# A change to a kernel

A Trainium2 kernel in Tile for eight cores. Each change is traced through the code before it is run; then its result is given, and at the end why.

## The inputs

From the reference program:

~~~python
kernel_name = 'mk_adj_ffn_d1_adj_r2_b35186'
~~~

The reference program's inputs, by name, type and shape, before any split over the cores:

~~~text
x: bfloat16 [10000, 128]
adj: bfloat16 [10000, 10000]
L0_gnn_item_feat: bfloat16 [10000, 128]
L0_gnn_W_item: bfloat16 [128, 128]
L0_gnn_b_item: bfloat16 [128]
L0_gnn_W_user: bfloat16 [128, 128]
L0_gnn_b_user: bfloat16 [128]
L0_ffn_Wg: bfloat16 [128, 8]
L0_ffn_bg: bfloat16 [8]
L0_ffn_bias: bfloat16 [8]
L0_ffn_W1: bfloat16 [8, 128, 256]
L0_ffn_b1: bfloat16 [8, 256]
L0_ffn_W2: bfloat16 [8, 256, 128]
L0_ffn_b2: bfloat16 [8, 128]
~~~

## The kernel

This version passes the check below.

~~~python
from contextlib import ExitStack
import concourse.tile as tile
from concourse import bass, mybir
from concourse.expressions import smax
from concourse.libnrt import CoreAddress, get_dma_mask_from_physical, logical_to_physical_core_id
BF = mybir.dt.bfloat16
F32 = mybir.dt.float32
U32 = mybir.dt.uint32
ACTF = mybir.ActivationFunctionType
ALU = mybir.AluOpType
POOL = mybir.EngineType.Pool
R = 1264
PRE = 112
QW = 2496
Q3 = 8720
N = 10000
EPS = 1e-5
GROUPS = [[0, 1], [2, 3], [4, 5], [6, 7], [8], [9]]
UNITS = [(0, 10), (10, 10), (20, 10), (30, 10)]
def input_shard_spec():
    return {}
def kernel(tc, ins, outs):
    import numpy as np
    nc = tc.nc
    adj, x, F = ins["adj"], ins["x"], ins["L0_gnn_item_feat"]
    out = outs[0]
    pid = nc.sync.partition_id()
    rowN = nc.sync.snap(pid * R, min_val=0, max_val=7 * R)
    rowP = nc.sync.snap(smax(pid * R - PRE, 0), min_val=0, max_val=7 * R - PRE)
    pid_a = nc.scalar.partition_id()
    rowA = nc.scalar.snap(pid_a * R, min_val=0, max_val=7 * R)
    rowPA = nc.scalar.snap(smax(pid_a * R - PRE, 0), min_val=0, max_val=7 * R - PRE)
    with ExitStack() as es:
        cpool = es.enter_context(tc.sbuf_pool(name="const", bufs=1))
        apool = es.enter_context(tc.sbuf_pool(name="adjp", bufs=6))
        epool = es.enter_context(tc.sbuf_pool(name="edge", bufs=4))
        tpool = es.enter_context(tc.sbuf_pool(name="tp", bufs=6))
        wpool = es.enter_context(tc.sbuf_pool(name="work", bufs=3))
        ps_g = es.enter_context(tc.psum_pool(name="psg", bufs=2))
        ps_h = es.enter_context(tc.psum_pool(name="psh", bufs=2))
        ps_y = es.enter_context(tc.psum_pool(name="psy", bufs=2))
        ps_m = es.enter_context(tc.psum_pool(name="psm", bufs=2))
        es.enter_context(tc.manual_schedule())
        def C(shape, dt, name):
            return cpool.tile(shape, dt, name=name)
        id_d = nc.inline_tensor(np.eye(128, dtype=mybir.dt.np(BF)), name="ident_d")
        io_d = nc.inline_tensor(np.tile(np.arange(8, dtype=np.float32), (128, 1)), name="iota_d")
        ident = C([128, 128], BF, "ident")
        iota = C([128, 8], F32, "iota")
        xt = C([128, 10, 128], BF, "xt")
        w2 = C([128, 2, 128], BF, "w2")
        ft = C([128, 40, 260], BF, "ft")
        bi = C([128, 128], BF, "bi")
        bu = C([1, 128], BF, "bu")
        ones = C([1, 128], BF, "ones")
        zer = C([128, 130], BF, "zer")
        brow = C([8, 256], BF, "brow")
        b2 = C([8, 128], BF, "b2")
        wg = C([128, 8], BF, "wg")
        gb2 = C([128, 2, 8], BF, "gb2")
        gb = C([128, 8], F32, "gb")
        W1 = C([128, 8, 256], BF, "W1")
        W2 = C([128, 8, 256], BF, "W2")
        mhalf = C([128, 10], F32, "mhalf")
        nc.gpsimd.memset(mhalf[:], -0.5)
        nc.vector.memset(ft[:, :, 0:2], 1.0)
        nc.vector.memset(ft[:, :, 258:260], 1.0)
        nc.vector.memset(ft[96:120, 20, :], 0.0)
        nc.vector.memset(ones[:], 1.0)
        nc.vector.memset(zer[:], 0.0)
        recv = [C([128, 7, len(g) * 128], BF, f"recv{i}") for i, g in enumerate(GROUPS)]
        def urows(t):
            if t < 8:
                return (rowN + (t // 2) * 256 + t % 2, 2, 128)
            return (rowN + 1024, 1, 128) if t == 8 else (rowP, 1, 128)
        nc.scalar.dma_start(out=ident[:], in_=id_d[:, :])
        nc.scalar.dma_start(out=w2[:, 0, :], in_=ins["L0_gnn_W_item"][:, :])
        nc.scalar.dma_start(out=w2[:, 1, :], in_=ins["L0_gnn_W_user"][:, :])
        def load_f(q):
            b0, nb = UNITS[q]
            for a in range(4):
                n = 9 if (q == 3 and a < 3) else nb
                c0 = a * QW + b0 * 64 if (a < 3 or b0 < 20) else Q3 + (b0 - 20) * 64
                k = int(a == 3 and b0 == 20)
                nc.sync.dma_start(out=ft[32 * a:32 * a + 32, b0 + k:b0 + n, 2:258],
                                  in_=F[c0 + 64 * k:c0 + n * 64, :].rearrange("(b i t) d -> i b (t d)", i=32, t=2))
                if k:
                    nc.sync.dma_start(out=ft[120:128, b0, 2:258], in_=F[c0 + 48:c0 + 64, :].rearrange("(i t) d -> i (t d)", t=2))
        chunks = {}
        def load_part(t, q, w):
            at = apool.tile([128, 4, 1280], BF, name="at") if w == 2 else epool.tile([128, 4, 640], BF, name="ate")
            r0, step, cnt = urows(t)
            for k in range(w):
                chunks[t, q + k] = at[:, :, 640 * k:640 * k + 640]
            for a in range(4):
                n = w * 640 - (64 if (q + w == 4 and a < 3) else 0)
                c0 = a * QW + q * 640 if (a < 3 or q < 2) else Q3 + (q - 2) * 640
                src = adj[bass.ds(r0, 128, step=step) if step > 1 else bass.ds(r0, 128), c0:c0 + n]
                nc.sync.dma_start(out=at[32 * a:32 * a + 32, :, 0:n], in_=src.rearrange("(n u) j -> u n j", u=32))
        def load_chunk(t, c):
            if t in (0, 9):
                load_part(t, 2 * c, 1)
                load_part(t, 2 * c + 1, 1)
            else:
                load_part(t, 2 * c, 2)
        load_part(0, 0, 1)
        load_f(0)
        for k in range(4):
            nc.scalar.dma_start(out=xt[:, 2 * k:2 * k + 2, :], in_=x[bass.ds(rowA + 256 * k, 256), :].rearrange("(p j) d -> p j d", j=2))
        nc.scalar.dma_start(out=xt[:, 8, :], in_=x[bass.ds(rowA + 1024, 128), :])
        nc.scalar.dma_start(out=xt[:, 9, :], in_=x[bass.ds(rowPA, 128), :])
        for q in range(1, 4):
            load_part(0, q, 1)
            load_f(q)
        load_chunk(1, 0)
        load_chunk(1, 1)
        nc.gpsimd.dma_start(out=bi[:], in_=ins["L0_gnn_b_item"][None, :].broadcast_to([128, 128]))
        nc.gpsimd.dma_start(out=bu[:], in_=ins["L0_gnn_b_user"][None, :])
        nc.gpsimd.dma_start(out=wg[:], in_=ins["L0_ffn_Wg"][:, :])
        nc.gpsimd.dma_start(out=gb2[:, 0, :], in_=ins["L0_ffn_bg"][None, :].broadcast_to([128, 8]))
        nc.gpsimd.dma_start(out=gb2[:, 1, :], in_=ins["L0_ffn_bias"][None, :].broadcast_to([128, 8]))
        nc.gpsimd.dma_start(out=iota[:], in_=io_d[:, :])
        nc.gpsimd.dma_start(out=brow[:], in_=ins["L0_ffn_b1"][:, :])
        nc.gpsimd.dma_start(out=b2[:], in_=ins["L0_ffn_b2"][:, :])
        WT = C([128, 2, 128], BF, "WT")
        p = ps_m.tile([128, 2, 128], BF, name="m_ps")
        for i in range(2):
            nc.tensor.transpose(p[:, i, :], w2[:, i, :], ident[:])
        nc.scalar.copy(out=WT[:], in_=p[:])
        b1T = C([128, 2, 8], F32, "b1T")
        xnT = C([128, 10, 128], BF, "xnT")
        def norm_stats(src, js, tag):
            nt = len(js)
            st = wpool.tile([128, nt, 6], F32, name=f"st{tag}")
            mv = wpool.tile([128, nt, 2], F32, name=f"mv{tag}")
            for i, j in enumerate(js):
                nc.vector.bn_stats(out=st[:, i, :], in_=src(j))
            for i in range(nt):
                nc.vector.bn_aggr(out=mv[:, i, :], in_=st[:, i, :])
            rs = wpool.tile([128, nt, 2], F32, name=f"rs{tag}")
            nc.gpsimd.tensor_scalar(out=mv[:, :, 1:2], in0=mv[:, :, 1:2], scalar1=EPS, scalar2=None, op0=ALU.add)
            nc.gpsimd.tensor_tensor(out=rs[:, :, 0:1], in0=mv[:, :, 1:2], in1=mhalf[:, 0:nt].unsqueeze(2), op=ALU.pow)
            nc.gpsimd.tensor_scalar(out=mv[:, :, 0:1], in0=mv[:, :, 0:1], scalar1=-1.0, scalar2=None, op0=ALU.mult)
            nc.gpsimd.tensor_tensor(out=rs[:, :, 1:2], in0=mv[:, :, 0:1], in1=rs[:, :, 0:1], op=ALU.mult)
            return rs
        def normalise(src, js, rs, tag):
            xn = wpool.tile([128, len(js), 128], BF, name=f"xn{tag}")
            for i, j in enumerate(js):
                nc.scalar.activation(out=xn[:, i, :], in_=src(j), func=ACTF.Identity, bias=rs[:, i, 1:2], scale=rs[:, i, 0:1])
            return xn
        def transpose_tiles(xn, n, dst):
            p = ps_m.tile([128, n, 128], BF, name="m_ps")
            for q in range(n):
                nc.tensor.transpose(p[:, q, :], xn[:, q, :], ident[:])
            nc.scalar.copy(out=dst, in_=p[:])
        def ln1_stages():
            st = []
            for js in ([0, 1, 2, 3], [4, 5, 6, 7], [8, 9]):
                d = {}
                def a(js=js, d=d):
                    d["rs"] = norm_stats(lambda j: xt[:, j, :], js, "a")
                def a2(js=js, d=d):
                    d["xn"] = normalise(lambda j: xt[:, j, :], js, d["rs"], "a")
                def b(js=js, d=d):
                    transpose_tiles(d["xn"], len(js), xnT[:, js[0]:js[-1] + 1, :])
                st.append((a, a2, b))
            def c():
                p = ps_m.tile([128, 2, 8], BF, name="m_ps")
                for k in range(2):
                    nc.tensor.transpose(p[:, k, :], brow[:, k:256:2], ident[0:8, 0:8])
                nc.scalar.copy(out=b1T[:], in_=p[:])
                nc.vector.tensor_add(out=gb[:], in0=gb2[:, 0, :], in1=gb2[:, 1, :])
            (s0, n0, t0), (s1, n1, t1), (s2, n2, t2) = st
            return [(s0, 0.0, 2.0), (s1, 0.0, 2.0), (n0, 0.0, 1.0), (s2, 0.0, 1.5), (t0, 0.25, 0.1), (n1, 0.0, 1.0),
                    (t1, 0.25, 0.5), (n2, 0.0, 0.8), (t2, 0.15, 0.1), (c, 0.1, 0.0)]
        cc = es.enter_context(tc.collective(replica_groups=[list(range(8))], shared_outs=[r[:] for r in recv], sems=len(GROUPS)))
        Ts = {}
        def transposes(t, q):
            at = chunks[t, q]
            T = tpool.tile([128, 10, 4, 64], BF, name="T")
            nb = 9 if q == 3 else 10
            nc.vector.transpose(T[:, 0:nb].rearrange("p b n u -> p n b u").bitcast(U32),
                                at[:, :, 0:nb * 64].rearrange("p n (b u) -> p n b u", u=64).bitcast(U32))
            if q == 3:
                nc.vector.transpose(T[96:128, 9].bitcast(U32), at[96:128, :, 576:640].bitcast(U32))
            Ts[t, q] = T
        Gs = {}
        def matmuls(t, q, half):
            T = Ts[t, q]
            if q == 0 and half == 0:
                Gs[t] = ps_g.tile([128, 130], F32, name="G")
                nc.tensor.matmul(Gs[t][:], lhsT=zer[:, 0:128], rhs=zer[:], start=True, stop=False)
            G = Gs[t]
            for b in range(5 * half, 5 * half + 5):
                p0 = 96 if (q == 3 and b == 9) else 0
                v = T[p0:128, b].rearrange("p n (u t) -> p (n u) t", t=2)
                last = q == 3 and b == 9
                nc.tensor.matmul(G[:, 0:129], lhsT=v[:, :, 0], rhs=ft[p0:128, 10 * q + b, 1:130], start=False, stop=False)
                nc.tensor.matmul(G[:, 1:130], lhsT=v[:, :, 1], rhs=ft[p0:128, 10 * q + b, 130:259], start=False, stop=last)
        gsum = {}
        def drain(t):
            gt = wpool.tile([128, 128], BF, name=f"gt{t % 2}")
            nc.scalar.copy(out=gt[:], in_=Gs[t][:, 1:129])
            s = wpool.tile([128, 1], F32, name=f"s{t % 2}")
            j2 = wpool.tile([128, 2], F32, name=f"sj{t % 2}")
            nc.scalar.activation(out=j2[:], in_=Gs[t][:, 0:130:129], func=ACTF.Copy, accum_out=s[:])
            gsum[t] = (gt, s)
        sent = {}
        def store(g, home, tgt):
            total = sum(bin(get_dma_mask_from_physical(logical_to_physical_core_id(home[0] + q, home[1]), tgt)).count("1") for q in range(1, 8))
            cc.wait_inc(cc.sems[g], total, acquire=[recv[g][:]])
            if g < 4:
                store_rows(R + 256 * g, 7, 256, recv[g][:])
            elif g == 4:
                store_rows(R + 1024, 7, 128, recv[g][:])
            else:
                store_rows(R - PRE, 7, 128, recv[g][0:PRE])
        def store_rows(r0, n, w, src):
            base = out[r0:N, :]
            dst = bass.AP(base.tensor, base.offset, [[w, src.shape[0]], [R * 128, n], [1, w]])
            nc.gpsimd.dma_start(out=dst, in_=src)
        def exchange(g, o):
            sent[g] = o
            for arm in tc.SwitchCoreId([POOL], n=128):
                r = arm.logical % 8
                home = arm.logical - r
                tgt = logical_to_physical_core_id(home, arm.node_id_4)
                if r:
                    peer = CoreAddress.from_physical(tgt)
                    mask = get_dma_mask_from_physical(arm.pa.phys, tgt)
                    cc.remote_dma(recv[g][:, r - 1, :], o[:].rearrange("p j d -> p (j d)"), remote_sem=cc.sems[g],
                                  pid=peer.pnc, routing_id=peer.rid, dma_engine_mask=mask)
                else:
                    if g == 0:
                        cc.wait_entry_barrier(synchronizes=[recv[0][:]])
                    if g < 4:
                        nc.gpsimd.dma_start(out=out[256 * g:256 * g + 256, :].rearrange("(p j) d -> p j d", j=2), in_=o[:])
                    elif g == 4:
                        nc.gpsimd.dma_start(out=out[1024:1152, :], in_=o[:, 0, :])
                    for q in ([g - 1] if 0 < g < 5 else [4, 5] if g == 5 else []):
                        store(q, (home, arm.node_id_4), tgt)
        def post_stages(g, final):
            js = GROUPS[g]
            nt = len(js)
            U = nt * 128
            d = {}
            W = wpool.tile
            def p1():
                p = ps_m.tile([128, nt, 128], BF, name="m_ps")
                for i, t in enumerate(js):
                    nc.tensor.transpose(p[:, i, :], gsum[t][0][:], ident[:])
                d["gT"] = W([128, nt, 128], BF, name="gT")
                nc.scalar.copy(out=d["gT"][:], in_=p[:])
            def p2():
                p = ps_m.tile([128, nt, 128], F32, name="m_ps")
                z = W([128, nt, 128], F32, name="z")
                d["x1"] = W([128, nt, 128], F32, name="x1")
                for i, t in enumerate(js):
                    nc.tensor.matmul(p[:, i, :], lhsT=xnT[:, t, :], rhs=WT[:, 1, :], start=True, stop=False)
                    nc.tensor.matmul(p[:, i, :], lhsT=ones[:], rhs=bu[:], start=False, stop=False)
                    nc.tensor.matmul(p[:, i, :], lhsT=d["gT"][:, i, :], rhs=WT[:, 0, :], start=False, stop=True)
                for i, t in enumerate(js):
                    nc.vector.scalar_tensor_tensor(out=z[:, i, :], in0=bi[:], scalar=gsum[t][1][:, 0:1], in1=p[:, i, :], op0=ALU.mult, op1=ALU.add)
                nc.vector.scalar_tensor_tensor(out=d["x1"][:], in0=z[:], scalar=0.0, in1=xt[:, js[0]:js[-1] + 1, :], op0=ALU.max, op1=ALU.add)
            def p3a():
                d["rs"] = norm_stats(lambda i: d["x1"][:, i, :], list(range(nt)), "b")
            def p3b():
                d["xn2"] = normalise(lambda i: d["x1"][:, i, :], list(range(nt)), d["rs"], "b")
            def p4():
                d["xT2"] = W([128, nt, 128], BF, name="xT2")
                transpose_tiles(d["xn2"], nt, d["xT2"][:])
            def p5():
                p = ps_m.tile([128, nt, 8], F32, name="m_ps")
                for i in range(nt):
                    nc.tensor.matmul(p[:, i, :], lhsT=d["xT2"][:, i, :], rhs=wg[:], start=True, stop=True)
                L = W([128, nt, 8], F32, name="L")
                nc.vector.tensor_tensor(out=L[:], in0=p[:], in1=gb[:].unsqueeze(1).broadcast_to([128, nt, 8]), op=ALU.add)
                M8 = d["M8"] = W([128, nt, 8], F32, name="M8")
                I8 = d["I8"] = W([128, nt, 8], U32, name="I8")
                for i in range(nt):
                    nc.vector.max(out=M8[:, i, :], in_=L[:, i, :])
                    nc.vector.max_index(out=I8[:, i, :], in_max=M8[:, i, :], in_values=L[:, i, :])
            def p6a():
                M8, I8 = d["M8"], d["I8"]
                ws = d["ws"] = W([128, nt, 4], F32, name="ws")
                nc.vector.tensor_sub(out=ws[:, :, 0:1], in0=M8[:, :, 1:2], in1=M8[:, :, 0:1])
                IF = W([128, nt, 2], F32, name="IF")
                nc.vector.tensor_copy(out=IF[:], in_=I8[:, :, 0:2])
                cb = d["cb"] = W([128, 2, nt, 8], F32, name="cb")
                nc.vector.tensor_tensor(out=cb[:], in0=iota[:].unsqueeze(1).unsqueeze(1).broadcast_to([128, 2, nt, 8]),
                                        in1=IF[:].rearrange("p n q -> p q n").unsqueeze(3).broadcast_to([128, 2, nt, 8]), op=ALU.is_equal)
            def p6b():
                ev = nc.vector if final else nc.gpsimd
                ws, cb = d["ws"], d["cb"]
                nc.scalar.activation(out=ws[:, :, 3:4], in_=ws[:, :, 0:1], func=ACTF.Sigmoid)
                nc.scalar.activation(out=ws[:, :, 2:3], in_=ws[:, :, 0:1], func=ACTF.Sigmoid, scale=-1.0)
                ev.tensor_tensor(out=cb[:], in0=cb[:], in1=ws[:, :, 2:4].rearrange("p n q -> p q n").unsqueeze(3).broadcast_to([128, 2, nt, 8]), op=ALU.mult)
                c = d["c"] = W([128, nt, 8], F32, name="c")
                ev.tensor_add(out=c[:], in0=cb[:, 0], in1=cb[:, 1])
                d["cbf"] = W([128, nt, 8], BF, name="cbf")
                ev.tensor_copy(out=d["cbf"][:], in_=c[:])
            def p7():
                p = ps_m.tile([8, nt, 128], BF, name="m_ps")
                for i in range(nt):
                    nc.tensor.transpose(p[:, i, :], d["cbf"][:, i, :], ident[:])
                d["cT"] = W([8, nt, 128], BF, name="cT")
                nc.scalar.copy(out=d["cT"][:], in_=p[:])
            def p8():
                p = ps_m.tile([128, nt, 128], F32, name="m_ps")
                for i in range(nt):
                    nc.tensor.matmul(p[:, i, :], lhsT=d["cT"][:, i, :], rhs=b2[:], start=True, stop=True)
                nc.vector.tensor_tensor(out=d["x1"][:], in0=d["x1"][:], in1=p[:], op=ALU.add)
            def ex(e):
                def run():
                    if e < 8:
                        ph = ps_h.tile([128, 2, U], F32, name="ph")
                        h = W([128, 2, U], BF, name="h")
                        for k in range(2):
                            nc.tensor.matmul(ph[:, k, :], lhsT=W1[:, e, k:256:2], rhs=d["xT2"][:].rearrange("p j u -> p (j u)"), start=True, stop=True)
                        for k in range(2):
                            nc.scalar.activation(out=h[:, k, :], in_=ph[:, k, :], func=ACTF.Relu, bias=b1T[:, k, e:e + 1], scale=1.0)
                        d["h", e] = h
                    if e > 0:
                        f = e - 1
                        h = d["h", f]
                        py = ps_y.tile([128, nt, 128], F32, name="py")
                        for i in range(nt):
                            for k in range(2):
                                nc.tensor.matmul(py[:, i, :], lhsT=h[:, k, 128 * i:128 * i + 128], rhs=W2[:, f, 128 * k:128 * k + 128], start=(k == 0), stop=(k == 1))
                        for i in range(nt):
                            c = d["c"][:, i, f:f + 1]
                            if final:
                                nc.vector.scalar_tensor_tensor(out=(d["o"] if f == 7 else d["x1"])[:, i, :], in0=py[:, i, :], scalar=c,
                                                               in1=d["x1"][:, i, :], op0=ALU.mult, op1=ALU.add)
                            else:
                                nc.scalar.activation(out=d["ys"][:, f, i, :], in_=py[:, i, :], func=ACTF.Copy, scale=c)
                return run
            def fin():
                if not final:
                    ys = d["ys"]
                    for w in (4, 2, 1):
                        nc.gpsimd.tensor_add(out=ys[:, 0:w], in0=ys[:, 0:w], in1=ys[:, w:2 * w])
                    nc.gpsimd.tensor_add(out=d["o"][:], in0=d["x1"][:], in1=ys[:, 0])
            def send():
                exchange(g, d["o"])
            def p56():
                if not final:
                    d["ys"] = W([128, 8, nt, 128], BF, name="ys")
                d["o"] = W([128, nt, 128], BF, name="o")
                p5()
                p6a()
            def p23():
                p2()
                p3a()
            k = nt / 2
            st = [(p1, 0.07 * nt, 0.5), (p23, 0.2 * nt, 1.8 + 0.6 * nt), (p3b, 0.0, 0.3 + 0.39 * nt), (p4, 0.07 * nt, 0.5), (p56, 0.05 * nt, 0.0),
                  (ex(0), 0.27 * k, 0.8), (p6b, 0.0, 1.2), (p7, 0.07 * nt, 0.3), (ex(1), 0.54 * k, 0.4), (p8, 0.07 * nt, 0.4)]
            st += [(ex(e), 0.54 * k, 0.3 + 0.9 * k) for e in range(2, 9)]
            return st + [(fin, 0.0, 0.0), (send, 0.0, 0.0)]
        hus = [(t, q, h) for t in range(10) for q in range(4) for h in range(2)]
        loads = [(t, c) for t in range(2, 10) for c in range(2)]
        active = [[1.0, ln1_stages()]]
        transposes(0, 0)
        transposes(0, 1)
        now, nu = 0.0, 0
        since = 0
        while hus or active:
            ready = [a for a in active if a[0] <= now]
            if hus and (not ready or since == 0):
                t, q, h = hus.pop(0)
                u = 4 * t + q
                if h == 0:
                    if u % 2 == 0 and loads:
                        load_chunk(*loads.pop(0))
                    if u == 2:
                        nc.sync.dma_start(out=W1[:], in_=ins["L0_ffn_W1"][:, :, :].rearrange("e d h -> d e h"))
                        nc.sync.dma_start(out=W2[:], in_=ins["L0_ffn_W2"][:, :, :].rearrange("e (p c) d -> p e (c d)", c=2))
                    if u + 2 < 40:
                        transposes((u + 2) // 4, (u + 2) % 4)
                matmuls(t, q, h)
                now += 0.69
                since = 1
                if q == 3 and h == 1:
                    drain(t)
                    g = next(i for i, js in enumerate(GROUPS) if t in js)
                    if t == GROUPS[g][-1]:
                        active.append([now + 0.5, post_stages(g, g >= 4)])
            else:
                if not ready:
                    ready = [min(active, key=lambda a: a[0])]
                    now = ready[0][0]
                a = ready[0]
                f, cost, lat = a[1].pop(0)
                f()
                now += cost
                a[0] = now + lat
                since = 1 if cost < 0.3 else 0
                if not a[1]:
                    active.remove(a)
~~~

## The check

Each version is built for the chip and then run in the instruction-level simulator with its race detector on. The run must end, and the outputs must be finite and agree with the reference within bounds. A version can fail by a data race, a semaphore race, a deadlock, NaN or inf, wrong values, a read of memory that it has not written, or a refusal by the build. The simulator fills memory that was never written with NaN and refuses most reads of bytes that still belong to an earlier tile. Tile gives a tile its slot at its first write; tiles of one tag take their slots in the order in which the code first writes them, while other ready work may be reordered; a deadlock over slots is found when the kernel is built.

## Change 1, to the kernel above

~~~diff
--- before.py
+++ after.py
@@ -15,7 +15,8 @@
 Q3 = 8720
 N = 10000
 EPS = 1e-5
-GROUPS = [[0, 1], [2, 3], [4, 5], [6, 7], [8], [9]]
+GROUPS = [[0], [1, 2], [3, 4], [5, 6], [7], [8], [9]]
+LAST = len(GROUPS) - 1
 UNITS = [(0, 10), (10, 10), (20, 10), (30, 10)]
 def input_shard_spec():
     return {}
@@ -35,7 +36,8 @@
         apool = es.enter_context(tc.sbuf_pool(name="adjp", bufs=6))
         epool = es.enter_context(tc.sbuf_pool(name="edge", bufs=4))
         tpool = es.enter_context(tc.sbuf_pool(name="tp", bufs=6))
-        wpool = es.enter_context(tc.sbuf_pool(name="work", bufs=3))
+        wpool = es.enter_context(tc.sbuf_pool(name="work", bufs=4))
+        ypool = es.enter_context(tc.sbuf_pool(name="ysum", bufs=2))
         ps_g = es.enter_context(tc.psum_pool(name="psg", bufs=2))
         ps_h = es.enter_context(tc.psum_pool(name="psh", bufs=2))
         ps_y = es.enter_context(tc.psum_pool(name="psy", bufs=2))
@@ -70,9 +72,10 @@
         nc.vector.memset(zer[:], 0.0)
         recv = [C([128, 7, len(g) * 128], BF, f"recv{i}") for i, g in enumerate(GROUPS)]
         def urows(t):
-            if t < 8:
-                return (rowN + (t // 2) * 256 + t % 2, 2, 128)
-            return (rowN + 1024, 1, 128) if t == 8 else (rowP, 1, 128)
+            if t == 9:
+                return (rowP, 1, 128)
+            js = next(js for js in GROUPS if t in js)
+            return (rowN + js[0] * 128 + t - js[0], len(js), 128)
         nc.scalar.dma_start(out=ident[:], in_=id_d[:, :])
         nc.scalar.dma_start(out=w2[:, 0, :], in_=ins["L0_gnn_W_item"][:, :])
         nc.scalar.dma_start(out=w2[:, 1, :], in_=ins["L0_gnn_W_user"][:, :])
@@ -105,10 +108,10 @@
                 load_part(t, 2 * c, 2)
         load_part(0, 0, 1)
         load_f(0)
-        for k in range(4):
-            nc.scalar.dma_start(out=xt[:, 2 * k:2 * k + 2, :], in_=x[bass.ds(rowA + 256 * k, 256), :].rearrange("(p j) d -> p j d", j=2))
-        nc.scalar.dma_start(out=xt[:, 8, :], in_=x[bass.ds(rowA + 1024, 128), :])
-        nc.scalar.dma_start(out=xt[:, 9, :], in_=x[bass.ds(rowPA, 128), :])
+        for js in GROUPS:
+            n = len(js)
+            src = x[bass.ds(rowPA if js[0] == 9 else rowA + js[0] * 128, 128 * n), :]
+            nc.scalar.dma_start(out=xt[:, js[0]:js[0] + n, :], in_=src.rearrange("(p j) d -> p j d", j=n))
         for q in range(1, 4):
             load_part(0, q, 1)
             load_f(q)
@@ -209,10 +212,9 @@
         def store(g, home, tgt):
             total = sum(bin(get_dma_mask_from_physical(logical_to_physical_core_id(home[0] + q, home[1]), tgt)).count("1") for q in range(1, 8))
             cc.wait_inc(cc.sems[g], total, acquire=[recv[g][:]])
-            if g < 4:
-                store_rows(R + 256 * g, 7, 256, recv[g][:])
-            elif g == 4:
-                store_rows(R + 1024, 7, 128, recv[g][:])
+            js = GROUPS[g]
+            if g < LAST:
+                store_rows(R + 128 * js[0], 7, 128 * len(js), recv[g][:])
             else:
                 store_rows(R - PRE, 7, 128, recv[g][0:PRE])
         def store_rows(r0, n, w, src):
@@ -233,11 +235,11 @@
                 else:
                     if g == 0:
                         cc.wait_entry_barrier(synchronizes=[recv[0][:]])
-                    if g < 4:
-                        nc.gpsimd.dma_start(out=out[256 * g:256 * g + 256, :].rearrange("(p j) d -> p j d", j=2), in_=o[:])
-                    elif g == 4:
-                        nc.gpsimd.dma_start(out=out[1024:1152, :], in_=o[:, 0, :])
-                    for q in ([g - 1] if 0 < g < 5 else [4, 5] if g == 5 else []):
+                    js = GROUPS[g]
+                    if g < LAST:
+                        rows = out[128 * js[0]:128 * (js[-1] + 1), :]
+                        nc.gpsimd.dma_start(out=rows.rearrange("(p j) d -> p j d", j=len(js)), in_=o[:])
+                    for q in ([g - 1] if g else []) + ([g] if g == LAST else []):
                         store(q, (home, arm.node_id_4), tgt)
         def post_stages(g, final):
             js = GROUPS[g]
@@ -318,7 +320,10 @@
                         for k in range(2):
                             nc.tensor.matmul(ph[:, k, :], lhsT=W1[:, e, k:256:2], rhs=d["xT2"][:].rearrange("p j u -> p (j u)"), start=True, stop=True)
                         for k in range(2):
-                            nc.scalar.activation(out=h[:, k, :], in_=ph[:, k, :], func=ACTF.Relu, bias=b1T[:, k, e:e + 1], scale=1.0)
+                            if final and k == 1 and e % 2:
+                                nc.vector.tensor_scalar(out=h[:, k, :], in0=ph[:, k, :], scalar1=b1T[:, k, e:e + 1], scalar2=0.0, op0=ALU.add, op1=ALU.max)
+                            else:
+                                nc.scalar.activation(out=h[:, k, :], in_=ph[:, k, :], func=ACTF.Relu, bias=b1T[:, k, e:e + 1], scale=1.0)
                         d["h", e] = h
                     if e > 0:
                         f = e - 1
@@ -345,7 +350,7 @@
                 exchange(g, d["o"])
             def p56():
                 if not final:
-                    d["ys"] = W([128, 8, nt, 128], BF, name="ys")
+                    d["ys"] = ypool.tile([128, 8, nt, 128], BF, name="ys")
                 d["o"] = W([128, nt, 128], BF, name="o")
                 p5()
                 p6a()
@@ -355,11 +360,11 @@
             k = nt / 2
             st = [(p1, 0.07 * nt, 0.5), (p23, 0.2 * nt, 1.8 + 0.6 * nt), (p3b, 0.0, 0.3 + 0.39 * nt), (p4, 0.07 * nt, 0.5), (p56, 0.05 * nt, 0.0),
                   (ex(0), 0.27 * k, 0.8), (p6b, 0.0, 1.2), (p7, 0.07 * nt, 0.3), (ex(1), 0.54 * k, 0.4), (p8, 0.07 * nt, 0.4)]
-            st += [(ex(e), 0.54 * k, 0.3 + 0.9 * k) for e in range(2, 9)]
+            st += [(ex(e), 0.54 * k, 0.2 + 0.5 * k) for e in range(2, 9)]
             return st + [(fin, 0.0, 0.0), (send, 0.0, 0.0)]
         hus = [(t, q, h) for t in range(10) for q in range(4) for h in range(2)]
         loads = [(t, c) for t in range(2, 10) for c in range(2)]
-        active = [[1.0, ln1_stages()]]
+        active = [[5.0, ln1_stages()]]
         transposes(0, 0)
         transposes(0, 1)
         now, nu = 0.0, 0
@@ -367,8 +372,16 @@
         while hus or active:
             ready = [a for a in active if a[0] <= now]
             if hus and (not ready or since == 0):
-                t, q, h = hus.pop(0)
+                t, q, h = hus[0]
                 u = 4 * t + q
+                arrival = 9.0 + 4.0 * q if t == 0 else 22.5 + 4.0 * (u // 2 - 1) + (3.5 if t > 2 else 0.0)
+                if now < arrival:
+                    nxt = min([a[0] for a in active] + [arrival])
+                    now = max(now, nxt)
+                    since = 1
+                    if now < arrival:
+                        continue
+                hus.pop(0)
                 if h == 0:
                     if u % 2 == 0 and loads:
                         load_chunk(*loads.pop(0))
@@ -384,7 +397,7 @@
                     drain(t)
                     g = next(i for i, js in enumerate(GROUPS) if t in js)
                     if t == GROUPS[g][-1]:
-                        active.append([now + 0.5, post_stages(g, g >= 4)])
+                        active.append([now + 0.5, post_stages(g, g >= LAST - 1)])
             else:
                 if not ready:
                     ready = [min(active, key=lambda a: a[0])]
~~~

### Trace

1. Hunks in order.
 - `GROUPS` becomes seven groups (1,2,2,2,1,1,1 tiles), with `LAST = 6`. `recv` tiles and `sems=len(GROUPS)` follow.
 - Pool "work" goes 3 to 4 bufs. A new pool "ysum" has 2 bufs.
 - `urows` derives start and step from the group.
 - `xt` loads go per group.
 - `store` and `exchange` take rows from `js`, and the deferred-store list is rewritten.
 - `ex`: for final groups with odd e, half k=1 of `h` comes from `nc.vector.tensor_scalar`.
 - `ys` moves to `ypool`.
 - Stage latency shrinks, LN1 starts at 5.0, an arrival model gates `hus`, and final means `g >= 5`.

2. SBUF space, in bytes per partition, rounded to 32.
 - Const without recv is 37472 (ft 20800, W1+W2 8192, xt+xnT 5120, the rest 3360). recv is 7·10·128·2 = 17920, unchanged by regrouping. Sum 55392.
 - adjp 6·10240 = 61440; edge 4·5120 = 20480; tp 6·5120 = 30720.
 - Work, per buf without ys: LN1 tags 1184; gt 512; s and sj 128; gT 512; z+x1 2048; stb/mvb/rsb 128; xnb+xT2 1024; L/M8/I8 192; ws, IF, cb, c, cbf 288; cT 512; h 1024; o 512. Sum 8064, times 4 = 32256.
 - ysum 2·4096 = 8192.
 - Total 208480. The Trainium skill's page on SBUF gives about 208 KiB usable, so about 4,300 bytes remain. The old total was 204512. Anything the collective reserves in SBUF is not printed. It fits.

3. PSUM. Four pools of 2 bufs, one tag each: G, ph (at most 2·256·4 = 2048 bytes), py 1024, m_ps at most 1024. That is eight banks, unchanged.

4. Row mapping.
 - Tile 0: `rowN`, step 1. Tile 1: rowN+128, step 2. Tile 2: rowN+256+2−1−128 arithmetic must be read from the code: `rowN + js[0] * 128 + t - js[0]` with js[0]=1 gives rowN+129, step 2. So group 1 covers rows 128 to 383, alternating. Tile 6: rowN+641, step 2. Tile 7: rowN+896. Tile 8: rowN+1024. Tile 9: rowP.
 - `xt` for [1,2] takes x rows rowA+128 to 383 as `(p j)`, so slot j at p is row 128+2p+j, matching adj.
 - Upper bound: 8848+1024+128 = 10000 = N. Tile 6 ends at 8848+641+254 = 9743.
 Mapping agrees and stays inside.

5. Output rows. Is any row missed or written twice?
 - Core 0 writes 128·js[0] to 128·(js[-1]+1) for g = 0..5, covering 0 to 1151.
 - `store_rows(R + 128 * js[0], 7, 128 * len(js), ...)` uses partition step w = 128·len, that is len rows per partition, matching `(p j)`.
 - g = 6 writes R−112 onwards, 112 partitions, filling rows 1152 to 1263 of each preceding block. Core 7 ends at 10000.
 - Deferred list: g=0 none, g=1 stores 0, ..., g=5 stores 4, g=6 stores 5 and 6. Each group is stored once, behind its own `cc.wait_inc(cc.sems[g], total, ...)`.
 Complete.

6. Schedule loop: can it spin, and does LN1 precede its readers in code order?
 - now=0: arrival of (0,0) is 9, nxt=5. s0 at 5 (next 7), s1 at 7 (next 9). At 9 the unit falls through: matmuls, now=9.69. n0 runs, next half to 10.38. s2 at 10.69, t0 at 12.19, n1 at 12.54, matmuls at 13 to 13.69, t1, second half to 14.63, n2, t2 at 15.43, c at 15.68.
 - `active` is then empty, and `min([...] + [arrival])` still has one element, so now=17.
 - Tile 0 drains near 22.4, after every write of `xnT`, `b1T` and `gb`.
 - With since==0 and a ready stage, now stays and since becomes 1, so the stage runs next. With nothing ready, every a[0] exceeds now, so time advances.
 No spin, no early read.

7. Slots of `ys`: could group g+2 first write before group g's `fin` in code order?
 - Tile t=2 ends about 41.3, t=4 at 60.8, t=6 at 76.8, t=7 at 84.8, t=8 at 92.8, t=9 at 100.8.
 - A two-tile group takes about 18.7, a one-tile group about 13.2, before slip behind matmuls. Group 0: 22.9 to 36. Group 1: 41.8 to 60.5. Group 2: 61.3 to 80. Group 3: 77.3 to 96. Group 4: 85.3 to 98.5.
 - `ys` is first written in ex(1). Group 3 does this near 86, with group 1 done by about 61. Group 4 does it near 92, with group 2 done near 80. Nineteen stages of up to 0.69 average perhaps 6 of slip, leaving group 2 before 88; moreover `ready[0]` favours the older group.
 Two slots serve groups 0 to 4. Final groups never allocate `ys`.

8. Slots of "work". `h` is written in ex(e) and last read in ex(e+1); a group holds two only inside one stage, one between. Groups 3, 4 and 5 can overlap near 97, so the worst case is 2+1+1 = 4, and Tile takes slots from a free pool. `x1`, `xT2`, `c` hold one per live group, three or so. `o` is first written in `fin` or ex(8) and freed after its send; group 4 needs only group 0's. m_ps, ph and py are each consumed in the stage that writes them. No cycle appears.

9. Could `exchange(4)` precede `exchange(3)`? Groups 3 and 4 end within a few units of each other. If it did, core 0's Pool would wait on `cc.sems[3]`, raised by peers whose sends do not wait on core 0's stores. Each group has its own semaphore, so the counts cannot mix. No hang either way.

10. The new Vector instruction: in0 `ph[:, k, :]` fp32 in PSUM (one PSUM tensor input), scalar1 `b1T` [128,1] fp32 in SBUF, scalar2 immediate, out bf16 in SBUF. add then max 0 is Relu(x+b). Legal and equal in value.
 - Collision question: with U=128, `ph` k=0 and k=1 are in one bank (1024 bytes), ScalarE reads one and VectorE the other. The Trainium skill's PSUM page says such a read pair on one bank and quadrant raises PSUM_COLLISION. The tile framework serializes two engines on one bank within a tensor and generates the semaphores, and both halves belong to the one tile `ph`. Closed by that tracking; `tc.manual_schedule()` is entered, and no `tile_critical` encloses it.
 - The two engines write disjoint columns of `h`; the next ex's matmuls read both through tracked dependencies.

11. Group 4 is now non-final with nt=1. `ys` is [128,8,1,128], the Pool sums use SBUF only, and `o` is written by `fin` before `send`. p6b on Pool touches ws and cb, both SBUF. Fine.

12. Weighing: rows, counts, slots and code order agree. The riskiest new access is the split read of `ph` by ScalarE and VectorE, closed by same-bank tracking inside one tile. Remaining risks are the about 4,300 spare bytes and the unseen limit on collective semaphores. The forecast is a pass.

Verdict before the run: it passes the check (chance of passing: 83 in 100).

### Result

The version passed the check.

## Why change 1 passed

A near version deadlocked:

~~~text
concourse.bass_interp.DeadlockException: Deadlock detected!
Tile x1_2586 (needed by I-2591, InstTensorScalarPtr from kernel.py::265) is waiting for a slot of tag 'x1' (without tag= or offset=, a tile's tag is its name) of pool 'work' (bufs=3); all of that tag's slots are held by x1_1838, x1_2056, x1_2458.
If the tiles on a line above must be live at the same time, raise bufs= for their tag or give some of them another tag.
Core 0, ins I-2594, InstBNStats from kernel.py::139 deadlocked waiting for instruction I-2591, InstTensorScalarPtr from kernel.py::265 to complete in instruction I-2594
[cut]
~~~

From that version to this one:

~~~diff
--- before.py
+++ after.py
@@ -37,5 +37,6 @@
         epool = es.enter_context(tc.sbuf_pool(name="edge", bufs=4))
         tpool = es.enter_context(tc.sbuf_pool(name="tp", bufs=6))
-        wpool = es.enter_context(tc.sbuf_pool(name="work", bufs=3))
+        wpool = es.enter_context(tc.sbuf_pool(name="work", bufs=4))
+        ypool = es.enter_context(tc.sbuf_pool(name="ysum", bufs=2))
         ps_g = es.enter_context(tc.psum_pool(name="psg", bufs=2))
         ps_h = es.enter_context(tc.psum_pool(name="psh", bufs=2))
@@ -350,5 +351,5 @@
             def p56():
                 if not final:
-                    d["ys"] = W([128, 8, nt, 128], BF, name="ys")
+                    d["ys"] = ypool.tile([128, 8, nt, 128], BF, name="ys")
                 d["o"] = W([128, nt, 128], BF, name="o")
                 p5()
@@ -360,9 +361,9 @@
             st = [(p1, 0.07 * nt, 0.5), (p23, 0.2 * nt, 1.8 + 0.6 * nt), (p3b, 0.0, 0.3 + 0.39 * nt), (p4, 0.07 * nt, 0.5), (p56, 0.05 * nt, 0.0),
                   (ex(0), 0.27 * k, 0.8), (p6b, 0.0, 1.2), (p7, 0.07 * nt, 0.3), (ex(1), 0.54 * k, 0.4), (p8, 0.07 * nt, 0.4)]
-            st += [(ex(e), 0.54 * k, 0.3 + 0.9 * k) for e in range(2, 9)]
+            st += [(ex(e), 0.54 * k, 0.2 + 0.5 * k) for e in range(2, 9)]
             return st + [(fin, 0.0, 0.0), (send, 0.0, 0.0)]
         hus = [(t, q, h) for t in range(10) for q in range(4) for h in range(2)]
         loads = [(t, c) for t in range(2, 10) for c in range(2)]
-        active = [[1.0, ln1_stages()]]
+        active = [[5.0, ln1_stages()]]
         transposes(0, 0)
         transposes(0, 1)
@@ -372,6 +373,14 @@
             ready = [a for a in active if a[0] <= now]
             if hus and (not ready or since == 0):
-                t, q, h = hus.pop(0)
+                t, q, h = hus[0]
                 u = 4 * t + q
+                arrival = 9.0 + 4.0 * q if t == 0 else 22.5 + 4.0 * (u // 2 - 1) + (3.5 if t > 2 else 0.0)
+                if now < arrival:
+                    nxt = min([a[0] for a in active] + [arrival])
+                    now = max(now, nxt)
+                    since = 1
+                    if now < arrival:
+                        continue
+                hus.pop(0)
                 if h == 0:
                     if u % 2 == 0 and loads:
~~~

The place most likely to break was slot supply in pool "work". A group's `x1` is first written in `p2` by the `scalar_tensor_tensor` and last read in `fin` or `ex(8)`, so every group whose stages overlap holds one slot.

In the near version, with `bufs=3`, tile `x1_2586` waited while `x1_1838`, `x1_2056` and `x1_2458` held all slots of tag `x1`; the build's run stopped there. Small groups at the end (`[7], [8], [9]`) start new post stages soon after one another, and that version's host clock had no arrival gate and longer `ex` latencies, so older groups could still be unfinished in code order when a fourth wrote `x1`. In code order the fourth's write then stands before the holders' last reads, so the work that would free a slot is queued behind the write that waits for one.

This version gives `wpool` four slots, spaces the half-units by `arrival`, and shortens the latency to `0.2 + 0.5 * k`, so groups finish earlier relative to the next. Which of these alone suffices was not run. `ys`, 4096 bytes per two-tile buffer, moves to `ypool` with two, which keeps four "work" slots within SBUF.

The rule comes from the message: tiles live together need as many slots of their tag.

On a chip. No chip run of this version is shown, and a pass in the simulator leaves that open.

The trace in hindsight. Step 8 decided it: it counted live groups against the four "work" slots and found enough, though with "three or so" for `x1` as an estimate, not a count. Step 2's byte total, 208480, bears out that the pools fit.

Step 9 is not decisive, but it holds. By default `cc.wait_inc` executes nothing and holds no engine; later accesses to `recv[g]` wait. Here the next access is the store, a DMA issued from `nc.gpsimd`, and a DMA's wait falls on its issuing queue, so core 0's Pool does wait on `cc.sems[3]`, at the store. Its conclusion stands.

Step 7's group timings are counted before slip; only its bound on group 2's end, "before 88", rests on a guessed slip of "perhaps 6". The pass settles the doubts over the spare bytes and the seven collective semaphores.

To carry over. When a change regroups work into smaller pieces emitted by a host-side schedule, count for each tag how many groups hold a tile between first write and last read in code order, and compare that with `bufs`.
